# A change to a kernel

A Trainium2 kernel in Tile. Each change is traced through the code before it is run; then its result is given, and at the end why.

## The inputs

From the reference program:

~~~python
kernel_name = 'mk_seq_preln_d2_jaxref_r8_3889a9'
~~~

The reference program's inputs, by name, type and shape:

~~~text
L0_attn_x: float32 [4, 512, 256]
L0_attn_w_project: float32 [768, 256]
L0_attn_w_out: float32 [256, 256]
L0_ffn_router_w: float32 [2048, 256]
L0_ffn_router_b: float32 [2048]
L0_ffn_expert_w: float32 [8, 256, 256]
L0_ffn_expert_b: float32 [8, 256]
L1_attn_w_qkv: float32 [3072, 256]
L1_attn_w_proj: float32 [256, 2048]
L1_ffn_gate_W_packed: int32 [2048, 128]
L1_ffn_gate_scales: float32 [2048, 8]
L1_ffn_up_W_packed: int32 [2048, 128]
L1_ffn_up_scales: float32 [2048, 8]
L1_ffn_down_W_packed: int32 [256, 1024]
L1_ffn_down_scales: float32 [256, 64]
~~~

## The kernel

This version passes the check below. Parts that the changes do not touch are left out, as marked.

~~~python
from contextlib import ExitStack
import concourse.bass as bass
import concourse.tile as tile
from concourse import mybir
from concourse._compat import with_exitstack
from concourse.masks import make_identity
F32 = mybir.dt.float32
BF16 = mybir.dt.bfloat16
I32 = mybir.dt.int32
AF = mybir.ActivationFunctionType
ALU = mybir.AluOpType
AX = mybir.AxisListType
PSUM = bass.MemoryType.PSUM
P = 128
HID = 256
NS, NB = 4, 512
NT = 16
NC = 4
NBLK = 4
EPS = 1e-5
NEG = -1.0e30
NH0 = 16
NE = 8
NKV, HPK = 4, 4
# ... lines 25 to 27 left out
def tile_transformer(
# ... lines 29 to 35 left out
    expert_w: bass.AP,
    w_qkv: bass.AP,
    w_proj: bass.AP,
    gate_w: bass.AP,
    gate_s: bass.AP,
    up_w: bass.AP,
    up_s: bass.AP,
    down_w: bass.AP,
    down_s: bass.AP,
    out: bass.AP,
):
# ... lines 47 to 62 stand in the diff
    )
    fold8 = const.tile([P, 8], F32, name="fold8")
    nc.vector.tensor_reduce(
        fold8, ident.rearrange("p (t b) -> p b t", b=8), AX.X, ALU.add
# ... lines 67 to 78 stand in the diff
        rs = small.tile([P, 4], F32, tag="ln_rs", name=f"ln_rs{j}")
        xn = pool.tile([P, 4, HID], F32, tag="xn", name=f"xn{j}")
        for t in range(4):
            nc.vector.bn_stats(st[:, t, :], xres[:, 4 * j + t, :])
            nc.vector.bn_aggr(mv[:, t, :], st[:, t, :])
        nc.scalar.activation(rs, mv[:, :, 1], AF.Sqrt, bias=eps_t)
        nc.vector.reciprocal(rs, rs)
        for t in range(4):
            src, dst = xres[:, 4 * j + t, :], xn[:, t, :]
            if deinterleave:
                src = src.rearrange("p (k two) -> p two k", two=2)
                dst = dst.rearrange("p (two k) -> p two k", two=2)
            nc.vector.tensor_scalar(
                dst, src, mv[:, t, 0:1], rs[:, t : t + 1], ALU.subtract, ALU.mult
            )
        return xn
    def transposed(xn, hc, ps_pool, tag, name):
        ps = ps_pool.tile([P, 4, P], F32, tag=tag, name=name)
        for t in range(4):
            nc.tensor.transpose(ps[:, t, :], xn[:, t, hc * P : (hc + 1) * P], ident)
        return ps
    def normed_T(j, pool, small, ps_pool, tag, deinterleave=False, out_pool=None):
        xn = layernorm(j, pool, small, deinterleave)
        xT = (out_pool or pool).tile([P, 2, 512], F32, tag="xT", name=f"xT{j}")
        for hc in range(2):
            ps = transposed(xn, hc, ps_pool, tag, f"xT_ps{j}_{hc}")
            nc.scalar.copy(xT[:, hc, :], ps.rearrange("p t q -> p (t q)"))
# ... lines 106 to 159 stand in the diff
        nc.gpsimd.memset(later, 0.0)
        nc.gpsimd.affine_select(
# ... lines 162 to 390 stand in the diff
        sc = pool.tile(shape, F32, tag="dq_s", name=f"dq_s{n}")
        nc.sync.dma_start(out=wi, in_=packed)
        for b in range(8):
            nc.sync.dma_start(out=sc[16 * b : 16 * b + 16], in_=scales(b))
        for half, dst in enumerate((low, high)):
            mi = pool.tile(shape, I32, tag="dq_m", name=f"dq_m{n}_{half}")
            si = pool.tile(shape, I32, tag="dq_i", name=f"dq_i{n}_{half}")
            a = pool.tile(shape, F32, tag="dq_a", name=f"dq_a{n}_{half}")
            b_ = pool.tile(shape, F32, tag="dq_b", name=f"dq_b{n}_{half}")
            if half:
# ... lines 401 to 423 left out
    with ExitStack() as l1:
        wb = l1.enter_context(tc.tile_pool(name="w_l1", bufs=1))
        wqkv = wb.tile([P, 2, NKV, HPK + 2, P], F32, name="wqkv")
        for hc in range(2):
            nc.sync.dma_start(out=wqkv[:, hc], in_=w_qkv[hc * P : (hc + 1) * P])
        wpj = wb.tile([P, NKV * HPK, HID], F32, name="wpj")
        nc.sync.dma_start(out=wpj, in_=w_proj.rearrange("(e p) h -> p e h", p=P))
        c1 = l1.enter_context(tc.tile_pool(name="l1_1", bufs=1))
# ... lines 432 to 519 stand in the diff
            xT = normed_T(j, c1, c1, ps_mm, "mm")
            v = c1.tile([P, 4, NKV, P], F32, tag="v", name=f"v{j}")
            for t in range(4):
                ps = ps_mm.tile([P, 512], F32, tag="mm", name=f"v1_ps{j}_{t}")
                for hc in range(2):
                    nc.tensor.matmul(
                        ps, lhsT=xT[:, hc, t * P : (t + 1) * P], rhs=wqkv[:, hc, :, HPK + 1, :],
                        start=hc == 0, stop=hc == 1,
                    )
                nc.scalar.copy(v[:, t].rearrange("p k d -> p (k d)"), ps)
            state[j] = xT, v, []
        def probs(j, kv):
            xT, _, _ = state[j]
            n = f"{j}_{kv}"
            qT = c1.tile([P, HPK, 512], F32, tag="qT", name=f"qT{n}")
            kT = c1.tile([P, 512], F32, tag="kT", name=f"kT1_{n}")
            for h in range(HPK + 1):
                ps = ps_mm.tile([P, 512], F32, tag="mm", name=f"qk1_ps{n}_{h}")
# ... lines 538 to 543 left out
            ps = ps_mm.tile([P, 4, HPK, 32], F32, tag="mm", name=f"s_{n}")
            for t in range(4):
                for c in range(NC):
                    at = t * P + 32 * c
# ... lines 548 to 556 left out
            sc = c2.tile([P, 16, 4], F32, tag="sc", name=f"sc{n}")
# ... lines 558 to 561 left out
            mx = c2.tile([P, 16], F32, tag="mx", name=f"mx1_{n}")
# ... lines 563 to 576 left out
        def mix(j, kv, pr):
            _, v, ys = state[j]
            if not kv:
                for i in range(2):
                    ys.append(ps_y.tile([P, 2, HID], F32, tag=f"y{i}", name=f"o1_{j}_{i}"))
# ... lines 582 to 592 left out
            avs = [
                ps_mm.tile([P, 4, HPK, 32], F32, tag="mm", name=f"a_{n}_{c}") for c in range(NC)
# ... lines 595 to 602 left out
            oq = oT.rearrange("p h (t c q) -> p c t h q", c=NC, q=32)
            for c in range(NC):
                nc.scalar.copy(oq[:, c], avs[c])
            last = kv == NKV - 1
            for t in range(4):
# ... lines 608 to 614 left out
                if last and t % 2:
                    both = xres[:, 4 * j + t - 1 : 4 * j + t + 1, :]
                    nc.vector.tensor_tensor(both, both, ys[t // 2], ALU.add)
        pending = None
        def attention_part(j, kv):
            nonlocal pending
            if kv == 0:
                if pending is not None:
                    mix(*pending)
                    pending = None
                start_block(j)
            pr = probs(j, kv)
# ... lines 627 to 649 stand in the diff
        d3 = f1.enter_context(tc.tile_pool(name="f1_3", bufs=3))
        ps_gu = f1.enter_context(tc.tile_pool(name="f1_gu", bufs=2, space=PSUM))
        ps_x = f1.enter_context(tc.tile_pool(name="f1_x", bufs=2, space=PSUM))
        ps_o = f1.enter_context(tc.tile_pool(name="f1_o", bufs=2, space=PSUM))
        wd = wd_p.tile([P, NJ, 2, HID], F32, name="wd")
        def inner(j):
            xT = normed_T(j, d2, d2, ps_x, "x", deinterleave=True)
            it = d2.tile([P, NJ, 2, 512], F32, tag="it", name=f"it{j}")
            for jj in range(NJ):
# ... lines 659 to 664 left out
                for par in range(2):
# ... lines 666 to 675 left out
                    th = d3.tile([P, 512], F32, tag="th", name=f"th_{n}")
# ... lines 677 to 680 left out
                    nc.vector.scalar_tensor_tensor(th, th, 1.0, gp, ALU.add, ALU.mult)
                    nc.vector.scalar_tensor_tensor(
                        it[:, jj, par, :], th, 0.5, up, ALU.mult, ALU.mult
                    )
            return it
        def down(j, it):
            for t in range(4):
                ps = ps_o.tile([P, HID], F32, tag="o", name=f"y_{j}_{t}")
                for c in range(2 * NJ):
                    nc.tensor.matmul(
                        ps, lhsT=it[:, c // 2, c % 2, t * P : (t + 1) * P],
# ... lines 692 to 700 stand in the diff
            if pending is not None:
                down(*pending)
            pending = (j, it)
        down(*pending)
def kernel(**inputs):
    import numpy as np
    import concourse.bacc as bacc
    from concourse.bass_utils import run_bass_kernel_spmd
    a = {k: np.asarray(v) for k, v in inputs.items()}
    def inner_units(m):
# ... lines 711 to 717 stand in the diff
        "bias": np.concatenate(
            [
                a["L0_ffn_router_b"].reshape(HID, NE).T.reshape(4, 512),
                a["L0_ffn_expert_b"].reshape(4, 512),
            ]
        ),
        "expert_w": a["L0_ffn_expert_w"].transpose(2, 0, 1),
        "w_qkv": a["L1_attn_w_qkv"].T.reshape(HID, NKV, HPK + 2, P),
        "w_proj": a["L1_attn_w_proj"].T,
        "gate_w": inner_units(a["L1_ffn_gate_W_packed"].T),
        "gate_s": inner_units(a["L1_ffn_gate_scales"].T).reshape(8, 2048),
        "up_w": inner_units(a["L1_ffn_up_W_packed"].T),
        "up_s": inner_units(a["L1_ffn_up_scales"].T).reshape(8, 2048),
        "down_w": a["L1_ffn_down_W_packed"].T.reshape(NJ, P, HID),
        "down_s": a["L1_ffn_down_scales"].T.reshape(NJ, 8, HID),
    }
    nc = bacc.Bacc("TRN2", target_bir_lowering=False, num_devices=1)
    arrays, args = {}, []
    for name, m in laid.items():
        m = np.ascontiguousarray(m)
        arrays[f"in_{name}"] = m
        args.append(
            nc.dram_tensor(
# ... lines 741 to 748 stand in the diff
~~~

## The check

Each version is built for the chip and then run in the instruction-level simulator with its race detector on. The run must end, and the outputs must be finite and agree with the reference within bounds. A version can fail by a data race, a semaphore race, a deadlock, NaN or inf, wrong values, a read of memory that it has not written, or a refusal by the build. The simulator fills memory that was never written with NaN and refuses most reads of bytes that still belong to an earlier tile. Tile gives a tile its slot at its first write; tiles of one tag take their slots in the order in which the code first writes them, while other ready work may be reordered; a deadlock over slots is found when the kernel is built. The race detector takes semaphore waits and drains, with what follows from them, as order. Queue order serves between TensorE's matmuls and transposes, except in the row-tile case below; on another engine it does not order a compute instruction's write after an earlier compute instruction's read, whatever the distance. It also counts as data races, when nothing orders them, two engines on one PSUM bank and 32-partition quadrant, reads included; two matmuls from different row tiles of one tiling mode into one bank and quadrant; and two Pool instructions in which different Q7 cores both read or both write the same 16 partitions, the cores being counted from each operand's start partition. A wait on an engine's compute instruction covers its earlier compute instructions. Most reads of SBUF or PSUM bytes last written under another tensor's name are refused, padding included.

## Change 1, to the kernel above

~~~diff
--- before.py
+++ after.py
@@ -47,16 +47,17 @@
     nc = tc.nc
     const = ctx.enter_context(tc.tile_pool(name="const", bufs=1))
     xres = const.tile([P, NT, HID], F32, name="xres")
-    def x_rows(dram, s, c, j):
-        rows = dram[s, j * P : (j + 1) * P, :].rearrange("(t c b) h -> c b t h", c=NC, b=8)
-        return rows[c]
-    def x_band(s, c, j):
-        at = 32 * c + 8 * s
-        return xres[at : at + 8, 4 * j : 4 * j + 4, :]
+    def load_x(j):
+        nc.sync.dma_start(
+            out=xres[:, 4 * j : 4 * j + 4, :], in_=x[:, 4 * j : 4 * j + 4, :]
+        )
+    load_x(0)
     ident = const.tile([P, P], F32, name="ident")
     make_identity(nc, ident)
     eps_t = const.tile([P, 1], F32, name="eps_t")
     nc.vector.memset(eps_t, EPS)
+    half_t = const.tile([P, 1], F32, name="half_t")
+    nc.vector.memset(half_t, 0.5)
     mask32 = const.tile([P, 32], F32, name="mask32")
     nc.vector.tensor_reduce(
         mask32, ident.rearrange("p (t b) -> p b t", b=32), AX.X, ALU.add
@@ -67,12 +68,16 @@
     )
     mask8 = const.tile([P, NS, 8], F32, name="mask8")
     nc.vector.tensor_copy(mask8, fold8.unsqueeze(1).to_broadcast([P, NS, 8]))
+    dn = ctx.enter_context(ExitStack())
+    ps_dn = dn.enter_context(tc.tile_pool(name="dn", bufs=2, space=PSUM))
     w_ffn0 = ctx.enter_context(ExitStack())
     wa = w_ffn0.enter_context(tc.tile_pool(name="w_ffn0", bufs=1, side="right"))
     rw = wa.tile([P, 2, NE, HID], F32, name="rw")
     ew = wa.tile([P, 2, NE, HID], F32, name="ew")
     bp = wa.tile([P, 512], BF16, name="bp")
     sel = wa.tile([P, 8, P], BF16, name="sel")
+    b1 = w_ffn0.enter_context(tc.tile_pool(name="f0_1", bufs=1, side="right"))
+    b2 = w_ffn0.enter_context(tc.tile_pool(name="f0_2", bufs=2, side="right"))
     def layernorm(j, pool, small, deinterleave=False):
         st = small.tile([P, 4, 6], F32, tag="ln_st", name=f"ln_st{j}")
         mv = small.tile([P, 4, 2], F32, tag="ln_mv", name=f"ln_mv{j}")
@@ -106,54 +111,131 @@
         return xT
     def add_residual(g, ps):
         nc.vector.tensor_tensor(xres[:, g, :], xres[:, g, :], ps, ALU.add)
+    xTs = {}
+    def dense(ps, g, w, pair, bias_at):
+        nc.tensor.matmul(
+            ps, lhsT=sel[:, bias_at + pair, :], rhs=bp, start=True, stop=False
+        )
+        xT = xTs[g // 4]
+        for hc in range(2):
+            nc.tensor.matmul(
+                ps, lhsT=xT[:, hc, (g % 4) * P : (g % 4 + 1) * P],
+                rhs=w[:, hc, 2 * pair : 2 * pair + 2, :].rearrange("p e o -> p (e o)"),
+                start=False, stop=hc == 1,
+            )
+    blocks_done = []
+    logits = {}
+    def router_pair(g, pair):
+        if not pair:
+            if g % 4 == 0:
+                assert g // 4 in blocks_done
+                xTs[g // 4] = normed_T(g // 4, b1, b2, ps_dn, "dn", out_pool=b2)
+            logits[g] = b2.tile([P, NE, HID], F32, tag="lg", name=f"lg{g}")
+        ps = ps_dn.tile([P, 512], F32, tag="dn", name=f"lg_ps{g}_{pair}")
+        dense(ps, g, rw, pair, 0)
+        nc.scalar.copy(
+            logits[g][:, 2 * pair : 2 * pair + 2, :].rearrange("p e o -> p (e o)"), ps
+        )
+    def top2(g):
+        d = logits.pop(g)
+        tt, stt = nc.vector.tensor_tensor, nc.vector.scalar_tensor_tensor
+        hi4 = b1.tile([P, 4, HID], F32, tag="hi4", name=f"hi4_{g}")
+        lo4 = b1.tile([P, 4, HID], F32, tag="lo4", name=f"lo4_{g}")
+        m2 = b1.tile([P, HID], F32, tag="m2", name=f"m2_{g}")
+        gap = b1.tile([P, HID], F32, tag="gap", name=f"gap_{g}")
+        th = b1.tile([P, HID], F32, tag="th", name=f"th_{g}")
+        w1 = b1.tile([P, HID], F32, tag="w1", name=f"w1_{g}")
+        c1 = b2.tile([P, NE], F32, tag="c1", name=f"c1_{g}")
+        c2 = b2.tile([P, NE], F32, tag="c2", name=f"c2_{g}")
+        tt(hi4, d[:, 0:4], d[:, 4:8], ALU.max)
+        tt(lo4, d[:, 0:4], d[:, 4:8], ALU.min)
+        yield True
+        lo2, hi2 = lo4[:, 0:2], lo4[:, 2:4]
+        tt(lo2, lo2, lo4[:, 2:4], ALU.max)
+        tt(hi2, hi4[:, 0:2], hi4[:, 2:4], ALU.max)
+        tt(hi4[:, 0:2], hi4[:, 0:2], hi4[:, 2:4], ALU.min)
+        tt(lo2, lo2, hi4[:, 0:2], ALU.max)
+        tt(gap, hi2[:, 0], hi2[:, 1], ALU.min)
+        tt(m2, lo2[:, 0], lo2[:, 1], ALU.max)
+        tt(m2, m2, gap, ALU.max)
+        tt(gap, hi2[:, 0], hi2[:, 1], ALU.max)
+        tt(gap, gap, m2, ALU.subtract)
+        nc.scalar.activation(th, gap, AF.Tanh, scale=0.5)
+        nc.scalar.activation(w1, th, AF.Identity, bias=half_t, scale=0.5)
+        yield True
+        tt(d, d, m2.unsqueeze(1).to_broadcast([P, NE, HID]), ALU.subtract)
+        left = gap
+        nc.vector.tensor_scalar(left, gap, 0.0, 1.0, ALU.is_equal, ALU.add)
+        tt(left, left, th, ALU.subtract)
+        for e in range(NE):
+            take = b2.tile([P, HID], F32, tag="take", name=f"take_{g}_{e}")
+            stt(
+                take, d[:, e], 0.0, left, ALU.is_equal, ALU.min, accum_out=c2[:, e : e + 1]
+            )
+            if e < NE - 1:
+                tt(left, left, take, ALU.subtract)
+            junk = b2.tile([P, HID], BF16, tag="junk", name=f"junk_{g}_{e}")
+            stt(junk, d[:, e], 0.0, w1, ALU.is_gt, ALU.mult, accum_out=c1[:, e : e + 1])
+            if e == 3:
+                yield True
+        stt(c1, c2, 0.5, c1, ALU.mult, ALU.add)
+        weights[g] = c1
+        yield True
+    weights = {}
+    def expert_pair(g, pair):
+        c = weights[g]
+        ps = ps_dn.tile([P, 2, HID], F32, tag="dn", name=f"eo{g}_{pair}")
+        dense(ps.rearrange("p e o -> p (e o)"), g, ew, pair, 4)
+        for i in range(2):
+            e = 2 * pair + i
+            nc.vector.scalar_tensor_tensor(
+                xres[:, g, :], ps[:, i], c[:, e : e + 1], xres[:, g, :], ALU.mult, ALU.add
+            )
+    def expert_pieces():
+        for pair in range(4):
+            router_pair(0, pair)
+            yield True
+        for g in range(NT):
+            steps = top2(g)
+            for pair in range(4):
+                next(steps)
+                if g + 1 < NT:
+                    router_pair(g + 1, pair)
+                yield True
+            for pair in range(4):
+                expert_pair(g, pair)
+                yield True
+    pieces = expert_pieces()
     with ExitStack() as l0:
         w0 = l0.enter_context(tc.tile_pool(name="w_l0", bufs=1))
         a1 = l0.enter_context(tc.tile_pool(name="l0_1", bufs=1))
         a2 = l0.enter_context(tc.tile_pool(name="l0_2", bufs=2))
-        a6 = l0.enter_context(tc.tile_pool(name="l0_6", bufs=6))
-        ps_sc = l0.enter_context(tc.tile_pool(name="l0_sc", bufs=3, space=PSUM))
-        ps_mm = l0.enter_context(tc.tile_pool(name="l0_mm", bufs=1, space=PSUM))
-        ps_av = l0.enter_context(tc.tile_pool(name="l0_av", bufs=1, space=PSUM))
-        xs = a1.tile([P, NS, 4, HID], F32, name="xs")
+        a3 = l0.enter_context(tc.tile_pool(name="l0_3", bufs=3))
+        ps_sc = l0.enter_context(tc.tile_pool(name="l0_sc", bufs=2, space=PSUM))
+        ps_mm = l0.enter_context(tc.tile_pool(name="l0_mm", bufs=2, space=PSUM))
         wp = w0.tile([P, 2, 768], F32, name="wp")
-        for s in range(NS):
-            eng = nc.scalar if s % 2 else nc.sync
-            for half in range(2):
-                eng.dma_start(
-                    out=xs[:, s, 2 * half : 2 * half + 2, :],
-                    in_=x[s].rearrange("(j p) h -> p j h", p=P)[:, 2 * half : 2 * half + 2],
-                )
-            if s == 0:
-                for hc in range(2):
-                    nc.gpsimd.dma_start(
-                        out=wp[:, hc, :], in_=w_project[hc * P : (hc + 1) * P, :]
-                    )
-        wo = w0.tile([P, 4, HID], F32, name="wo")
-        wq = w0.tile([P, 2, NH0, 32], F32, name="wq")
-        wk = w0.tile([P, 2, NH0, 32], F32, name="wk")
-        nc.gpsimd.memset(wq, 0.0)
-        nc.gpsimd.memset(wk, 0.0)
-        nc.gpsimd.memset(wo, 0.0)
-        for j in range(4):
-            nc.sync.dma_start(
-                out=wo[32 * j : 32 * j + 16, :, :],
-                in_=w_out.rearrange("(g j d) o -> j d g o", j=4, d=16)[j],
-            )
-        for j in range(NBLK):
-            for c in range(NC):
-                for s in range(NS):
-                    nc.sync.dma_start(out=x_band(s, c, j), in_=x_rows(x, s, c, j))
         for hc in range(2):
-            nc.sync.dma_start(out=rw[:, hc], in_=router_w[hc * P : (hc + 1) * P])
-        for hc in range(2):
-            nc.sync.dma_start(out=ew[:, hc], in_=expert_w[hc * P : (hc + 1) * P])
-        quads = ident.rearrange("p (j d) -> p j d", d=32)
-        shift_row = w0.tile([P, 1], F32, name="shift_row")
-        nc.vector.tensor_reduce(
-            shift_row, quads[:, :, 0:1].rearrange("p j d -> p d j"), AX.X, ALU.add
-        )
-        den_col = w0.tile([P, 4], F32, name="den_col")
-        nc.gpsimd.tensor_copy(den_col, quads[:, :, 16])
+            eng = nc.sync if hc else nc.scalar
+            eng.dma_start(out=wp[:, hc, :], in_=w_project[hc * P : (hc + 1) * P, :])
+        wo = w0.tile([P, 2, HID], F32, name="wo")
+        shift_row = mask32[:, 0:1]
+        kall = w0.tile([P, 4, NBLK, NS, P], F32, name="kall")
+        qsb = [w0.tile([P, 2, NS, P], F32, name=f"qs{i}") for i in range(4)]
+        maxes = [w0.tile([P, 4, 4, 32], F32, name=f"mx{i}") for i in range(2)]
+        va = w0.tile([P, NBLK * NS * NH0 * 17 + 15], F32, name="va")
+        per_block = NS * NH0 * 17
+        def blank(j):
+            eng = nc.vector if not j else nc.gpsimd
+            eng.tensor_copy(
+                kall[:, :, j].rearrange("p g s q -> p g (s q)"),
+                shift_row.unsqueeze(1).to_broadcast([P, 4, 512]),
+            )
+            to = va.shape[1] if j == NBLK - 1 else (j + 1) * per_block
+            eng.memset(va[:, j * per_block : to], 1.0)
+        blank(0)
+        for i in range(2):
+            nc.gpsimd.memset(qsb[i], 0.0)
+            nc.gpsimd.memset(maxes[i], 0.0)
         ident_h = w0.tile([P, P], BF16, name="ident_h")
         nc.gpsimd.tensor_copy(ident_h, ident)
         later = w0.tile([P, P], BF16, name="later")
@@ -162,229 +244,292 @@
             out=later, in_=later, compare_op=ALU.is_ge, fill=NEG,
             base=0, pattern=[[-1, P]], channel_multiplier=1,
         )
-        maxes, values_of = [], []
-        for i in range(2):
-            m = w0.tile([P, 4, 4, 32], F32, name=f"mx{i}")
-            nc.gpsimd.memset(m, 0.0)
-            maxes.append(m)
-        for i in range(2):
-            va = w0.tile([P, 4, NH0, 32], F32, name=f"va{i}")
-            nc.gpsimd.memset(va[:, :, :, 16:32], 0.0)
-            nc.gpsimd.memset(va[:, :, :, 16:17], 1.0)
-            values_of.append(va)
-        bs = a1.tile([P, 512], F32, name="bs")
-        br = a1.tile([P, 512], F32, name="br")
-        bh = a1.tile([P, 512], BF16, name="bh")
-        nc.gpsimd.memset(bs, 0.0)
-        nc.gpsimd.memset(bp, 0.0)
-        for i in range(3):
-            nc.sync.dma_start(out=bs[32 * i : 32 * i + 8, :], in_=bias)
-        nc.gpsimd.tensor_copy(bh, bs)
-        nc.gpsimd.tensor_copy(bp[0:32], bh[0:32])
-        nc.gpsimd.tensor_tensor(br, bs, bh, ALU.subtract)
-        nc.gpsimd.tensor_copy(bh, br)
-        nc.gpsimd.tensor_copy(bp[32:64], bh[32:64])
-        nc.gpsimd.tensor_tensor(br, br, bh, ALU.subtract)
-        nc.gpsimd.tensor_copy(bp[64:96], br[64:96])
-        for i in range(8):
-            nc.gpsimd.tensor_copy(sel[:, i, :], mask32[:, i : i + 1].to_broadcast([P, P]))
-        aT = a1.tile([P, 4, NT * NC, NS, 8], F32, name="aT")
-        st = a1.tile([P, 16, 6], F32, name="st")
-        mv = a1.tile([P, 16, 2], F32, name="mv")
-        rs = a1.tile([P, 16], F32, name="rs")
-        def statistics(s0, s1):
-            for s in range(s0, s1):
-                for t in range(4):
-                    nc.vector.bn_stats(st[:, 4 * s + t, :], xs[:, s, t, :])
-                    nc.vector.bn_aggr(mv[:, 4 * s + t, :], st[:, 4 * s + t, :])
-            r = rs[:, 4 * s0 : 4 * s1]
-            nc.scalar.activation(r, mv[:, 4 * s0 : 4 * s1, 1], AF.Sqrt, bias=eps_t)
-            nc.vector.reciprocal(r, r)
-        xTs = {}
-        def sequence(s):
-            xT = a2.tile([P, 2, 512], F32, tag="xT0", name=f"xT0_{s}")
-            for t in range(4):
-                i = 4 * s + t
-                nc.vector.tensor_scalar(
-                    xs[:, s, t, :], xs[:, s, t, :], mv[:, i, 0:1], rs[:, i : i + 1],
-                    ALU.subtract, ALU.mult,
-                )
-            ps = ps_sc.tile([P, 2, 4, P], F32, tag="sc", name=f"x0_ps{s}")
+        nc.gpsimd.memset(qsb[2], 0.0)
+        nc.gpsimd.memset(qsb[3], 0.0)
+        def biases():
+            bs = a2.tile([P, 512], F32, tag="stage", name="bs")
+            br = a2.tile([P, 512], F32, tag="stage", name="br")
+            bh = a2.tile([P, 512], BF16, tag="oq", name="bh")
+            nc.gpsimd.memset(bs, 0.0)
+            nc.gpsimd.memset(bp, 0.0)
+            for i in range(3):
+                nc.sync.dma_start(out=bs[32 * i : 32 * i + 8, :], in_=bias)
+            nc.gpsimd.tensor_copy(bh, bs)
+            nc.gpsimd.tensor_copy(bp[0:32], bh[0:32])
+            nc.gpsimd.tensor_tensor(br, bs, bh, ALU.subtract)
+            nc.gpsimd.tensor_copy(bh, br)
+            nc.gpsimd.tensor_copy(bp[32:64], bh[32:64])
+            nc.gpsimd.tensor_tensor(br, br, bh, ALU.subtract)
+            nc.gpsimd.tensor_copy(bp[64:96], br[64:96])
+            for i in range(8):
+                nc.gpsimd.tensor_copy(sel[:, i, :], mask32[:, i : i + 1].to_broadcast([P, P]))
+        def load_pair(w, dram, n):
+            hc, e = divmod(n, 4)
+            nc.sync.dma_start(
+                out=w[:, hc, 2 * e : 2 * e + 2],
+                in_=dram[hc * P : (hc + 1) * P, 2 * e : 2 * e + 2],
+            )
+        def project(j, xT, half, i):
+            at = 256 * i + 128 * half
+            ps = ps_mm.tile([P, 512], F32, tag="mm", name=f"qk_ps{j}_{half}_{i}")
             for hc in range(2):
-                for t in range(4):
-                    nc.tensor.transpose(
-                        ps[:, hc, t, :], xs[:, s, t, hc * P : (hc + 1) * P], ident
-                    )
-            nc.scalar.copy(xT[:, 0, :], ps[:, 0].rearrange("p t q -> p (t q)"))
-            nc.vector.tensor_copy(xT[:, 1, :], ps[:, 1].rearrange("p t q -> p (t q)"))
-            xTs[s] = xT
-            va = values_of[s % 2]
-            for c in range(0, 4, 2):
-                ps = ps_mm.tile([P, 2, HID], F32, tag="mm", name=f"v_ps{s}_{c}")
-                for i in range(2):
-                    for hc in range(2):
-                        nc.tensor.matmul(
-                            ps[:, i], lhsT=xT[:, hc, (c + i) * P : (c + i + 1) * P],
-                            rhs=wp[:, hc, 512:768], start=hc == 0, stop=hc == 1,
-                        )
-                nc.scalar.copy(
-                    va[:, c : c + 2, :, 0:16], ps.rearrange("p c (h d) -> p c h d", d=16)
-                )
-        unit = {}
-        def project(u):
-            s, g = divmod(u, 4)
-            q0 = a2.tile([P, 512], F32, tag="q0", name=f"q0_{u}")
-            kT = a2.tile([P, 512], F32, tag="kT", name=f"kT_{u}")
-            qa = a2.tile([P, 512], F32, tag="qa", name=f"qa_{u}")
-            ps = ps_sc.tile([P, 2, 512], F32, tag="sc", name=f"qk_ps{u}")
-            for i, w in enumerate((wq, wk)):
+                nc.tensor.matmul(
+                    ps, lhsT=wp[:, hc, at : at + P],
+                    rhs=xT[:, hc].rearrange("p s q -> p (s q)"), start=hc == 0, stop=hc == 1,
+                )
+            stage = a2.tile([P, 512], F32, tag="stage", name=f"stage{j}_{half}_{i}")
+            nc.scalar.copy(stage, ps)
+            for r in range(8):
+                h = 32 * (r % 4)
+                if i:
+                    to = kall[h + 1 : h + 17, 2 * half + r // 4, j]
+                else:
+                    to = qsb[(2 * j + half) % 4][h + 1 : h + 17, r // 4]
+                nc.sync.dma_start(
+                    out=to.rearrange("p s q -> p (s q)"), in_=stage[16 * r : 16 * r + 16]
+                )
+        def values(j, xT, s):
+            ps = ps_mm.tile([P, 2, HID], F32, tag="mm", name=f"v_ps{j}_{s}")
+            for i in range(2):
                 for hc in range(2):
                     nc.tensor.matmul(
-                        ps[:, i],
-                        lhsT=w[:, hc, 4 * g : 4 * g + 4, :].rearrange("p h d -> p (h d)"),
-                        rhs=xTs[s][:, hc, :], start=hc == 0, stop=hc == 1,
-                    )
-            nc.scalar.copy(q0, ps[:, 0])
-            nc.scalar.activation(kT, ps[:, 1], AF.Identity, bias=shift_row)
-            unit[u] = q0, kT, qa, {}
-        def greatest(u, i):
-            q0, kT, qa, _ = unit[u]
-            nk = (i + 1) * P
-            tiles = []
-            for pair in range(2):
-                ps = ps_sc.tile([P, 2, 512], F32, tag="sc", name=f"s1_{u}_{i}_{pair}")
-                tiles.append(ps)
+                        ps[:, i], lhsT=xT[:, hc, s + i], rhs=wp[:, hc, 512:768],
+                        start=hc == 0, stop=hc == 1,
+                    )
+            at = j * per_block
+            to = va[:, at : at + per_block].rearrange("p (s h d) -> p s h d", s=NS, d=17)
+            nc.scalar.copy(
+                to[:, s : s + 2, :, 0:16], ps.rearrange("p s (h d) -> p s h d", d=16)
+            )
+        def prepare(j):
+            xn = layernorm(j, a1, a1)
+            yield True
+            xT = a1.tile([P, 2, NS, P], F32, tag="xT0", name=f"xT0_{j}")
+            for hc in range(2):
+                ps = transposed(xn, hc, ps_mm, "mm", f"x0_ps{j}_{hc}")
+                nc.scalar.copy(
+                    xT[:, hc].rearrange("p s (g b) -> p s g b", b=8),
+                    ps.rearrange("p t q -> p (t q)").rearrange(
+                        "p (g s b) -> p s g b", s=NS, b=8
+                    ),
+                )
+                yield True
+            for half in range(2):
+                for i in range(2):
+                    project(j, xT, half, i)
+                    yield True
+            for s in (0, 2):
+                values(j, xT, s)
+                yield True
+        batches = []
+        for j in range(NBLK):
+            n = (4, 2, 1, 1)[j]
+            for s in range(NS):
+                batches += [(j, s, range(g, g + n)) for g in range(0, 4, n)]
+        NBT = len(batches)
+        open_scores = {}
+        def queries(j, g):
+            return qsb[(2 * j + g // 2) % 4][:, g % 2]
+        def greatest(n):
+            j, s, gs = batches[n]
+            nk = (j + 1) * P
+            tiles = [
+                ps_sc.tile([P, 2, 512], F32, tag="sc", name=f"s1_{n}_{pair}")
+                for pair in range(2)
+            ]
+            for b, g in enumerate(gs):
+                for h in range(4):
+                    r = slice(32 * h, 32 * h + 32)
+                    nc.tensor.matmul(
+                        tiles[h // 2][:, h % 2, b * nk : (b + 1) * nk].rearrange(
+                            "p (c k) -> p c k", k=P
+                        ),
+                        lhsT=queries(j, g)[r, s], rhs=kall[r, g, : j + 1, s, :],
+                        start=b == 0, stop=False,
+                    )
+            open_scores[n] = tiles
+        def mask(n):
+            j, s, gs = batches[n]
+            nk, nb = (j + 1) * P, len(gs)
+            tiles = open_scores.pop(n)
+            for ps in tiles:
                 for h in range(2):
-                    r = 32 * (2 * pair + h)
-                    nc.tensor.matmul(
-                        ps[:, h, :nk], lhsT=q0[r : r + 32, i * P : (i + 1) * P],
-                        rhs=kT[r : r + 32, :nk], start=True, stop=False,
-                    )
+                    for b in range(nb):
+                        to = b * nk + j * P
+                        nc.tensor.matmul(
+                            ps[:, h, to : to + P], lhsT=ident_h, rhs=later,
+                            start=False, stop=b == nb - 1,
+                        )
             for pair, ps in enumerate(tiles):
-                for h in range(2):
-                    nc.tensor.matmul(
-                        ps[:, h, nk - P : nk], lhsT=ident_h, rhs=later, start=False, stop=True
-                    )
                 nc.vector.tensor_reduce(
-                    maxes[u % 2][:, i, 2 * pair : 2 * pair + 2, 0], ps[:, :, :nk],
-                    AX.X, ALU.max,
-                )
-        def shift(u):
-            q0, kT, qa, _ = unit[u]
-            ps = ps_mm.tile([P, 512], F32, tag="mm", name=f"mxT_{u}")
-            for i in range(4):
+                    maxes[n % 2][:, :nb, 2 * pair : 2 * pair + 2, 0].rearrange("p b h -> p h b"),
+                    ps[:, :, : nb * nk].rearrange("p h (b k) -> p h b k", b=nb), AX.X, ALU.max,
+                )
+        def shift(n):
+            j, s, gs = batches[n]
+            ps = ps_mm.tile([P, 4, P], F32, tag="mm", name=f"mxT_{n}")
+            for b in range(len(gs)):
                 nc.tensor.transpose(
-                    ps[:, i * P : (i + 1) * P],
-                    maxes[u % 2][:, i].rearrange("p h d -> p (h d)"), ident,
-                )
-            nc.vector.tensor_tensor(qa, q0, ps, ALU.subtract)
-        def powers(u, c):
-            q0, kT, qa, pts = unit[u]
-            nq = 512 - c * P
-            tiles = []
-            for pair in range(2):
-                ps = ps_sc.tile([P, 2, 512], F32, tag="sc", name=f"s2_{u}_{c}_{pair}")
-                tiles.append(ps)
-                for h in range(2):
-                    r = 32 * (2 * pair + h)
-                    nc.tensor.matmul(
-                        ps[:, h, :nq], lhsT=kT[r : r + 32, c * P : (c + 1) * P],
-                        rhs=qa[r : r + 32, c * P :], start=True, stop=True,
-                    )
+                    ps[:, b], maxes[n % 2][:, b].rearrange("p h d -> p (h d)"), ident
+                )
+            for b in range(0, len(gs), 2):
+                m = min(2, len(gs))
+                g = gs[b]
+                q = qsb[(2 * j + g // 2) % 4][:, g % 2 : g % 2 + m, s, :]
+                nc.vector.tensor_tensor(q, q, ps[:, b : b + m], ALU.subtract)
+        powers_of = {}
+        def powers(n):
+            j, s, gs = batches[n]
+            nk, nb = (j + 1) * P, len(gs)
+            tiles = [
+                ps_sc.tile([P, 2, 512], F32, tag="sc", name=f"s2_{n}_{pair}")
+                for pair in range(2)
+            ]
+            for b, g in enumerate(gs):
+                for c in range(j + 1):
+                    at = b * nk + c * P
+                    for h in range(4):
+                        r = slice(32 * h, 32 * h + 32)
+                        nc.tensor.matmul(
+                            tiles[h // 2][:, h % 2, at : at + P],
+                            lhsT=kall[r, g, c, s, :], rhs=queries(j, g)[r, s],
+                            start=True, stop=True,
+                        )
+            powers_of[n] = []
             for pair, ps in enumerate(tiles):
-                pt = a6.tile([P, 2, 512], F32, tag="pt", name=f"pt_{u}_{c}_{pair}")
-                nc.scalar.activation(pt[:, :, :nq], ps[:, :, :nq], AF.Exp, scale=0.25)
+                pt = a3.tile([P, 2, 512], F32, tag="pt", name=f"pt_{n}_{pair}")
+                nc.scalar.activation(
+                    pt[:, :, : nb * nk], ps[:, :, : nb * nk], AF.Exp, scale=0.25
+                )
+                last = pt[:, :, : nb * nk].rearrange("p h (b k) -> p h b k", b=nb)[
+                    :, :, :, j * P :
+                ]
+                pattern = [[0, 2], [0, nb], [1, P]]
+                if nb == 1:
+                    last, pattern = last[:, :, 0], [[0, 2], [1, P]]
                 nc.gpsimd.affine_select(
-                    out=pt[:, :, :P], in_=pt[:, :, :P], compare_op=ALU.is_ge, fill=0.0,
-                    base=0, pattern=[[0, 2], [1, P]], channel_multiplier=-1,
-                )
-                pts[c, pair] = pt
+                    out=last, in_=last, compare_op=ALU.is_ge, fill=0.0,
+                    base=0, pattern=pattern, channel_multiplier=-1,
+                )
+                powers_of[n].append(pt)
         avs_of = {}
-        def mixed(u, c):
-            s, g = divmod(u, 4)
-            _, _, _, pts = unit[u]
-            nq = 512 - c * P
-            if c == 0:
-                avs_of[u] = ps_av.tile([P, 512], F32, tag="av", name=f"av_{u}")
-            av = avs_of[u]
-            for r in range(4):
-                nc.tensor.matmul(
-                    av[32 * r : 32 * r + 32, c * P :],
-                    lhsT=values_of[s % 2][:, c, 4 * g + r, :],
-                    rhs=pts[c, r // 2][:, r % 2, :nq], start=c == 0, stop=c == 3,
-                )
-            if c == 3:
-                avs = a6.tile([P, 512], F32, tag="avs", name=f"avs_{u}")
-                nc.scalar.copy(avs, av)
-                avs_of[u] = avs
-        def normalise(s):
-            ps = ps_mm.tile([P, 4, 4, 4], F32, tag="mm", name=f"den_{s}")
+        def mixed(n):
+            j, s, gs = batches[n]
+            nb = len(gs)
+            av = ps_mm.tile([P, 4, P], F32, tag="mm", name=f"av_{n}")
+            for b, g in enumerate(gs):
+                for c in range(j + 1):
+                    for r in range(4):
+                        at = c * per_block + (s * NH0 + 4 * g + r) * 17
+                        of = (b * (j + 1) + c) * P
+                        nc.tensor.matmul(
+                            av[32 * r : 32 * r + 32, b], lhsT=va[:, at : at + 32],
+                            rhs=powers_of[n][r // 2][:, r % 2, of : of + P],
+                            start=b == 0 and c == 0, stop=b == nb - 1 and c == j,
+                        )
+            del powers_of[n]
+            if gs[0] == 0:
+                avs_of[j, s] = a2.tile([P, 4, P], F32, tag="avs", name=f"avs_{j}_{s}")
+            nc.scalar.copy(avs_of[j, s][:, gs[0] : gs[0] + nb], av[:, :nb])
+        aTs = {}
+        def divided(j, s):
+            avs = avs_of.pop((j, s))
+            ps = ps_mm.tile([P, NH0, 32], F32, tag="mm", name=f"av_T{j}_{s}")
             for g in range(4):
-                for i in range(4):
-                    nc.tensor.matmul(
-                        ps[:, g, i], lhsT=avs_of[4 * s + g][:, i * P : (i + 1) * P],
-                        rhs=den_col, start=True, stop=True,
-                    )
-            rden = a2.tile([P, 4, 4, 4], F32, tag="rden", name=f"rden_{s}")
-            nc.vector.reciprocal(rden, ps)
-            for g in range(4):
-                wide = a2.tile([P, 4, 4, 32], F32, tag="wide", name=f"wide_{s}_{g}")
-                nc.gpsimd.tensor_copy(
-                    wide.rearrange("p i h d -> p (i h) d"),
-                    rden[:, g].rearrange("p i h -> p (i h)").unsqueeze(2)
-                    .to_broadcast([P, 16, 32]),
-                )
-                ps = ps_mm.tile([P, 4, P], F32, tag="mm", name=f"rdT_{s}_{g}")
-                for i in range(4):
-                    nc.tensor.transpose(
-                        ps[:, i], wide[:, i].rearrange("p h d -> p (h d)"), ident
-                    )
-                nc.vector.tensor_tensor(
-                    aT[:, g, :, s, :],
-                    avs_of[4 * s + g].rearrange("p (g b) -> p g b", b=8),
-                    ps.rearrange("p i (g b) -> p (i g) b", b=8), ALU.mult,
-                )
-        statistics(0, 1)
-        for i, w in enumerate((wq, wk)):
-            for hc in range(2):
-                nc.vector.tensor_copy(
-                    w[:, hc, :, 1:17],
-                    wp[:, hc, i * 256 : (i + 1) * 256].rearrange("p (h d) -> p h d", d=16),
-                )
-        sequence(0)
-        statistics(1, 4)
-        project(0)
-        for i in range(4):
-            greatest(0, i)
-        shift(0)
-        project(1)
-        for u in range(4 * NS):
-            s, g = divmod(u, 4)
-            if g == 1 and s + 1 < NS:
-                sequence(s + 1)
-            for i in range(4):
-                if u + 1 < 4 * NS:
-                    greatest(u + 1, i)
-                powers(u, i)
-                if i:
-                    mixed(u, i - 1)
-                if i == 1 and g == 0 and s:
-                    normalise(s - 1)
-            if u + 1 < 4 * NS:
-                shift(u + 1)
-            mixed(u, 3)
-            if u + 2 < 4 * NS:
-                project(u + 2)
-        normalise(NS - 1)
-        for t in range(NT):
-            ps = ps_sc.tile([P, 2, 512], F32, tag="sc", name=f"o0_{t}")[:, 0, :HID]
-            for g in range(4):
-                nc.tensor.matmul(
-                    ps, lhsT=aT[:, g, NC * t : NC * t + NC].rearrange("p c s b -> p (c s b)"),
-                    rhs=wo[:, g, :],
-                    start=g == 0, stop=g == 3,
-                )
-            add_residual(t, ps)
+                nc.tensor.transpose(
+                    ps[:, 4 * g : 4 * g + 4].rearrange("p h d -> p (h d)"), avs[:, g], ident
+                )
+            rden = a2.tile([P, NH0], F32, tag="rden", name=f"rden_{j}_{s}")
+            nc.vector.reciprocal(rden, ps[:, :, 16])
+            oq = a2.tile([P, NH0, 16], F32, tag="oq", name=f"oq_{j}_{s}")
+            nc.vector.tensor_tensor(
+                oq, ps[:, :, 0:16], rden.unsqueeze(2).to_broadcast([P, NH0, 16]), ALU.mult
+            )
+            yield True
+            if not s:
+                aTs[j] = a1.tile([P, 2, 16, NS, 8], F32, tag="aT", name=f"aT{j}")
+            ps = ps_mm.tile([P, 2, P], F32, tag="mm", name=f"oq_T{j}_{s}")
+            for k in range(2):
+                nc.tensor.transpose(
+                    ps[:, k], oq[:, 8 * k : 8 * k + 8].rearrange("p h d -> p (h d)"), ident
+                )
+            nc.scalar.copy(aTs[j][:, :, :, s, :], ps.rearrange("p k (g b) -> p k g b", b=8))
+            yield True
+            if s == NS - 1:
+                yield from attended(j)
+        def attended(j):
+            for t in (0, 2):
+                ps = ps_mm.tile([P, 2, HID], F32, tag="mm", name=f"o0_{j}_{t}")
+                for i in range(2):
+                    for k in range(2):
+                        nc.tensor.matmul(
+                            ps[:, i],
+                            lhsT=aTs[j][:, k, 4 * (t + i) : 4 * (t + i) + 4].rearrange(
+                                "p g s b -> p (g s b)"
+                            ),
+                            rhs=wo[:, k, :], start=k == 0, stop=k == 1,
+                        )
+                both = xres[:, 4 * j + t : 4 * j + t + 2, :]
+                nc.vector.tensor_tensor(both, both, ps, ALU.add)
+                yield True
+            blocks_done.append(j)
+        load_x(1)
+        for piece in prepare(0):
+            pass
+        nc.sync.dma_start(out=wo, in_=w_out.rearrange("(k p) o -> p k o", p=P))
+        blank(1)
+        greatest(0)
+        mask(0)
+        done = []
+        owed = 0.0
+        for n in range(NBT):
+            j, s, gs = batches[n]
+            new = not n or batches[n - 1][0] != j
+            if new:
+                inputs = prepare(j + 1) if j + 1 < NBLK else iter(())
+                rate = 9 / (2 * sum(b[0] == j for b in batches) - 3)
+                due = 0.0
+            if n + 1 < NBT:
+                if batches[n + 1][0] != j:
+                    for piece in inputs:
+                        pass
+                greatest(n + 1)
+            shift(n)
+            if n + 1 < NBT:
+                mask(n + 1)
+            for slot in range(2):
+                if slot:
+                    powers(n)
+                if done and next(done[0], None) is None:
+                    done.pop(0)
+                due += rate
+                while due >= 1.0:
+                    due -= 1.0
+                    next(inputs, None)
+                if blocks_done:
+                    owed += (0, 1.0, 0.8, 0.8)[j]
+                while owed >= 1.0:
+                    owed -= 1.0
+                    next(pieces)
+            if n:
+                mixed(n - 1)
+                if batches[n - 1][2][-1] == 3:
+                    done.append(divided(*batches[n - 1][:2]))
+            if n < 8:
+                w, dram = (rw, router_w) if n < 4 else (ew, expert_w)
+                load_pair(w, dram, 2 * n % 8)
+                load_pair(w, dram, 2 * n % 8 + 1)
+            if n == 0:
+                biases()
+            if n in (3, 7):
+                blank((n + 1) // 4 + 1)
+            if n in (4, 8):
+                load_x(n // 4 + 1)
+        mixed(NBT - 1)
+        done.append(divided(*batches[NBT - 1][:2]))
+        for results in done:
+            for piece in results:
+                pass
     def dequant(pool, n, packed, scales, low, high):
         shape = list(low.shape)
         wi = pool.tile(shape, I32, tag="dq_w", name=f"dq_w{n}")
@@ -432,88 +577,6 @@
         c2 = l1.enter_context(tc.tile_pool(name="l1_2", bufs=2))
         ps_mm = l1.enter_context(tc.tile_pool(name="l1_mm", bufs=4, space=PSUM))
         ps_y = l1.enter_context(tc.tile_pool(name="l1_y", bufs=1, space=PSUM))
-        ps_o = l1.enter_context(tc.tile_pool(name="f0_o", bufs=2, space=PSUM))
-        f0 = l1.enter_context(ExitStack())
-        b1 = f0.enter_context(tc.tile_pool(name="f0_1", bufs=1, side="right"))
-        b2 = f0.enter_context(tc.tile_pool(name="f0_2", bufs=2, side="right"))
-        xTs = {}
-        def dense(ps, g, w, pair, bias_at):
-            nc.tensor.matmul(
-                ps, lhsT=sel[:, bias_at + pair, :], rhs=bp, start=True, stop=False
-            )
-            xT = xTs[g // 4]
-            for hc in range(2):
-                nc.tensor.matmul(
-                    ps, lhsT=xT[:, hc, (g % 4) * P : (g % 4 + 1) * P],
-                    rhs=w[:, hc, 2 * pair : 2 * pair + 2, :].rearrange("p e o -> p (e o)"),
-                    start=False, stop=hc == 1,
-                )
-        def router(g):
-            if g % 4 == 0:
-                xTs[g // 4] = normed_T(g // 4, b1, b2, ps_mm, "mm", out_pool=b2)
-            lg = b2.tile([P, NE, HID], F32, tag="lg", name=f"lg{g}")
-            for pair in range(4):
-                ps = ps_mm.tile([P, 512], F32, tag="mm", name=f"lg_ps{g}_{pair}")
-                dense(ps, g, rw, pair, 0)
-                nc.scalar.copy(
-                    lg[:, 2 * pair : 2 * pair + 2, :].rearrange("p e o -> p (e o)"), ps
-                )
-            return lg
-        def top2(g, d):
-            tt, stt = nc.vector.tensor_tensor, nc.vector.scalar_tensor_tensor
-            hi4 = b1.tile([P, 4, HID], F32, tag="hi4", name=f"hi4_{g}")
-            lo4 = b1.tile([P, 4, HID], F32, tag="lo4", name=f"lo4_{g}")
-            hi2 = b1.tile([P, 2, HID], F32, tag="hi2", name=f"hi2_{g}")
-            lo2 = b1.tile([P, 2, HID], F32, tag="lo2", name=f"lo2_{g}")
-            m2 = b1.tile([P, HID], F32, tag="m2", name=f"m2_{g}")
-            gap = b1.tile([P, HID], F32, tag="gap", name=f"gap_{g}")
-            w1 = b1.tile([P, HID], F32, tag="w1", name=f"w1_{g}")
-            w2 = b1.tile([P, HID], F32, tag="w2", name=f"w2_{g}")
-            tt(hi4, d[:, 0:4], d[:, 4:8], ALU.max)
-            tt(lo4, d[:, 0:4], d[:, 4:8], ALU.min)
-            tt(hi2, hi4[:, 0:2], hi4[:, 2:4], ALU.max)
-            tt(hi4[:, 0:2], hi4[:, 0:2], hi4[:, 2:4], ALU.min)
-            tt(lo2, lo4[:, 0:2], lo4[:, 2:4], ALU.max)
-            tt(lo2, lo2, hi4[:, 0:2], ALU.max)
-            tt(gap, hi2[:, 0], hi2[:, 1], ALU.min)
-            tt(m2, lo2[:, 0], lo2[:, 1], ALU.max)
-            tt(m2, m2, gap, ALU.max)
-            tt(gap, hi2[:, 0], hi2[:, 1], ALU.max)
-            tt(gap, gap, m2, ALU.subtract)
-            nc.scalar.activation(w1, gap, AF.Sigmoid)
-            nc.scalar.activation(w2, gap, AF.Sigmoid, scale=-1.0)
-            tt(d, d, m2.unsqueeze(1).to_broadcast([P, NE, HID]), ALU.subtract)
-            left = b1.tile([P, HID], F32, tag="left", name=f"left_{g}")
-            nc.vector.tensor_scalar(left, gap, 0.0, None, ALU.is_equal)
-            stt(left, w2, 2.0, left, ALU.mult, ALU.add)
-            c1 = b2.tile([P, NE], F32, tag="c1", name=f"c1_{g}")
-            c2 = b2.tile([P, NE], F32, tag="c2", name=f"c2_{g}")
-            for e in range(NE):
-                take = b2.tile([P, HID], F32, tag="take", name=f"take_{g}_{e}")
-                stt(
-                    take, d[:, e], 0.0, left, ALU.is_equal, ALU.min, accum_out=c2[:, e : e + 1]
-                )
-                if e < NE - 1:
-                    tt(left, left, take, ALU.subtract)
-                junk = b2.tile([P, HID], BF16, tag="junk", name=f"junk_{g}_{e}")
-                stt(junk, d[:, e], 0.0, w1, ALU.is_gt, ALU.mult, accum_out=c1[:, e : e + 1])
-            stt(c1, c2, 0.5, c1, ALU.mult, ALU.add)
-            return c1
-        def experts(g, c):
-            for pair in range(4):
-                ps = ps_o.tile([P, 2, HID], F32, tag="o", name=f"eo{g}_{pair}")
-                dense(ps.rearrange("p e o -> p (e o)"), g, ew, pair, 4)
-                for i in range(2):
-                    e = 2 * pair + i
-                    nc.vector.scalar_tensor_tensor(
-                        xres[:, g, :], ps[:, i], c[:, e : e + 1], xres[:, g, :],
-                        ALU.mult, ALU.add,
-                    )
-        logits = {0: router(0)}
-        def expert_tile(g):
-            if g + 1 < NT:
-                logits[g + 1] = router(g + 1)
-            experts(g, top2(g, logits.pop(g)))
         seen = mask8.rearrange("p s b -> p (s b)").unsqueeze(1).to_broadcast([P, 16, 32])
         state = {}
         def start_block(j):
@@ -627,23 +690,28 @@
             if pending is not None:
                 mix(*pending)
             pending = (j, kv, pr)
-        for k in range(NBLK):
-            for i in range(4):
-                if k:
-                    attention_part(k - 1, i)
-                expert_tile(4 * k + i)
-        f0.close()
+        def some_pieces(n):
+            for _ in range(n):
+                next(pieces, None)
+        some_pieces(8)
+        for j in range(2):
+            for kv in range(NKV):
+                attention_part(j, kv)
+                some_pieces(9)
+        assert next(pieces, None) is None
         w_ffn0.close()
         wc = ctx.enter_context(tc.tile_pool(name="w_ffn1", bufs=1, side="right"))
         wg = wc.tile([P, 2, NJ, 2, P], F32, name="wg")
         wu = wc.tile([P, 2, NJ, 2, P], F32, name="wu")
         dq = l1.enter_context(tc.tile_pool(name="l1_dq", bufs=2))
-        for kv in range(NKV):
-            attention_part(NBLK - 1, kv)
-            for q in (2 * kv, 2 * kv + 1):
+        for j in range(2, NBLK):
+            for kv in range(NKV):
+                attention_part(j, kv)
+                q = NKV * (j - 2) + kv
                 dequant_in(dq, "g", gate_w, gate_s, wg, q)
                 dequant_in(dq, "u", up_w, up_s, wu, q)
         mix(*pending)
+    dn.close()
     with ExitStack() as f1:
         wd_p = f1.enter_context(tc.tile_pool(name="f1_w", bufs=1))
         d2 = f1.enter_context(tc.tile_pool(name="f1_2", bufs=2))
@@ -692,9 +760,9 @@
                         rhs=wd[:, c // 2, c % 2, :], start=c == 0, stop=c == 2 * NJ - 1,
                     )
                 add_residual(4 * j + t, ps)
-            for c in range(NC):
-                for s in range(NS):
-                    nc.sync.dma_start(out=x_rows(out, s, c, j), in_=x_band(s, c, j))
+            nc.sync.dma_start(
+                out=out[:, 4 * j : 4 * j + 4, :], in_=xres[:, 4 * j : 4 * j + 4, :]
+            )
         pending = None
         for j in range(NBLK):
             it = inner(j)
@@ -711,7 +779,8 @@
         m = m.reshape(*m.shape[:-1], NJ, P, 2)
         return np.swapaxes(m, -1, -2)
     laid = {
-        "x": a["L0_attn_x"],
+        "x": a["L0_attn_x"].reshape(NS, NT, NC, 8, HID).transpose(2, 0, 3, 1, 4)
+        .reshape(P, NT, HID),
         "w_project": a["L0_attn_w_project"].T,
         "w_out": a["L0_attn_w_out"].T,
         "router_w": a["L0_ffn_router_w"].reshape(HID, NE, HID).transpose(2, 1, 0),
@@ -741,8 +810,9 @@
                 f"in_{name}", m.shape, mybir.dt.from_np(m.dtype), kind="ExternalInput"
             ).ap()
         )
-    args.append(nc.dram_tensor("out_0", (NS, NB, HID), F32, kind="ExternalOutput").ap())
+    args.append(nc.dram_tensor("out_0", (P, NT, HID), F32, kind="ExternalOutput").ap())
     with tile.TileContext(nc) as tc:
         tile_transformer(tc, *args)
     r = run_bass_kernel_spmd(nc, [arrays], core_ids=[0])
-    return r.results[0]["out_0"]
+    o = np.asarray(r.results[0]["out_0"]).reshape(NC, NS, 8, NT, HID)
+    return np.ascontiguousarray(o.transpose(1, 3, 0, 2, 4)).reshape(NS, NB, HID)
~~~

### Trace

1. Hunks in order.
 - Setup: `x_rows`/`x_band` become `load_x(j)`, one DMA into `xres[:, 4j:4j+4]`; `load_x(0)` is issued. `half_t` is new. Pool `dn` takes 2 PSUM banks; `f0_1`/`f0_2` open early, on the right.
 - Router, top2 and experts become the generator `expert_pieces`, with PSUM from `dn`.
 - Layer 0 attention is rewritten: `kall`, `qsb[4]`, `va`, `maxes[2]`, `batches`, `prepare(j)`, and a loop over n with slots. Tags are `sc` (2 tiles of 2 banks) and `mm` (2 banks).
 - Layer 1: the experts' pools go, and `some_pieces` drains the generator. `dn.close()` precedes the FFN.
 - Output and host: one DMA per block, and host transposes.

2. PSUM. Layer 0 uses dn 2 + sc 2×2 + mm 2 = 8 banks. Layer 1 uses dn 2 + mm 4 + y0, y1 = 8. The FFN uses 8. All fit the 8 banks.

3. SBUF in layer 0, bytes per partition, padded to 32.
 - const: 16384+512+32+32+128+32+128 = 17248.
 - wa: 16384+16384+1024+2048 = 35840.
 - b1: hi4, lo4, four 1 KiB tiles, xn = 16384.
 - b2: 2×(4096+8192+1024+512+96+32+32+32+32) = 28096.
 - w0: 6144+2048+32768+16384+4096+17472+512 = 79424.
 - a1: 12448. a2: 2×5184 = 10368. a3: 12288.
 The sum is 212096 against about 212,800, so it fits with about 700 bytes spare.

4. Host layout. `reshape(NS, NT, NC, 8, HID).transpose(2, 0, 3, 1, 4)` puts partition 32c+8s+b against tile t, token 32t+8c+b. The old `x_band` used `32 * c + 8 * s`, so it agrees. The output inverse `reshape(NC, NS, 8, NT, HID).transpose(1, 3, 0, 2, 4)` restores (s, t, c, b).

5. Are row tiles kept apart in `greatest`? Head h goes to `tiles[h // 2][:, h % 2, ...]`, one bank per 32-row tile. Batches b share a bank on disjoint columns with `start=b == 0`; later ones find clear bits and overwrite, as the Trainium skill's PSUM page says of `first_mm`. `mask` then adds full-height matmuls to the diagonal columns. `powers` uses the same bank split, and each of its matmuls is complete alone. No conflict there.

6. `qsb` is reused two blocks later, and its row 32h still holds the old -max. Is the result shifted? Scores get the constant -old per query, the new maximum becomes max-old, and the subtraction leaves -old-(max-old) = -max. The softmax is unchanged.

7. Does `va[:, at : at + 32]` read past what is filled? For block 0, s=3, head 15: at = 63·17 = 1071, and the read ends at 1103, past `per_block` = 1088. `blank(1)` before the loop fills that. Block 1 needs `blank(2)` (end of n=3), used from n=5 on; block 2 needs `blank(3)` (n=7). The last block is filled to `va.shape[1]`. Closed.

8. The order of `prepare(j)` against its feeds. The batch counts are 4, 8, 16, 16, so n=0..3 is j=0 and n=4..11 is j=1. At n=0, `prepare(1)` starts with rate 9/5 = 1.8, after `load_x(1)` and `blank(1)`. It is drained by the time `if batches[n + 1][0] != j` holds, at n=3. Good for block 1.

9. At n=4, `new` is true, so `inputs = prepare(2)`, with `rate = 9 / (2 * 8 - 3)` = 0.692 and `due = 0.0`. Slot 0 gives due 0.692 and no step. Slot 1 gives 1.385, so `while due >= 1.0` runs `next(inputs, None)`, whose first section is `xn = layernorm(j, a1, a1)` with j=2. That traces `nc.vector.bn_stats(st[:, t, :], xres[:, 4 * j + t, :])`, reading `xres[:, 8:12]`. Who wrote those bytes? Only `load_x(0)` (0:4) and `load_x(1)` (4:8) have been traced. `if n in (4, 8): load_x(n // 4 + 1)` comes at the end of the same iteration, after the slot loop: `load_x(2)` follows the read. Nothing else writes tiles 8..11; `attended` has touched at most block 0. So `bn_stats` reads never-written memory.

10. Could scheduling rescue it? The read is traced first, so the later DMA becomes a write after read and is made to wait for the Vector instructions. `xres` already has its slot from `load_x(0)`, so the build has no slot to refuse. The read happens on every schedule. Even a surviving run would then carry NaN through k and v of block 2.

11. Block 3: `prepare(3)` starts at n=12, after `load_x(3)` at n=8. Only block 2 is early.

12. Remaining places, briefly.
 - `load_pair` fills `rw` at n=0..3 and `ew` at n=4..7. `blocks_done` gets 0 near n=8 (14 slots from n=2), so the first router and expert steps follow the loads.
 - About 58 pieces run in layer 0 and 80 follow, against 132, so the final assertion holds.
 - `biases` takes two `stage` slots and one `oq` slot, and it frees them itself.
 - `half_t` is set by memset before `activation(w1, ...)`. 0.5·tanh(gap/2)+0.5 is sigmoid(gap), and `left` = 1+equal-th matches 2·w2+equal.

13. Weighing: space, banks, row tiles and layout hold. One fault is certain: at n=4 slot 1 `layernorm(2)` reads `xres[:, 8:12]` before `load_x(2)` is issued. The forecast is a failure by a read of unwritten memory, with NaN as the nearest alternative label for the same event.

Verdict before the run: it reads memory that it has not written, or goes out of bounds (chance of passing: 4 in 100).

### Result

The version read memory that it had not written, or went out of bounds.

~~~text
RuntimeError: Attempt to read data for sbuf tensor xres_58 (id: 6) accessed memory that's uninitialized
~~~

## Trying a fix

Step 9 found it: the message's `xres_58` is `xres`, whose tiles 8 to 11 `layernorm(2)` reads at n=4 before `load_x(2)`. The load must be traced by the end of n=3, beside `blank(2)`; block 3 moves likewise to n=7.

~~~diff
--- before.py
+++ after.py
@@ -524,6 +524,5 @@
             if n in (3, 7):
                 blank((n + 1) // 4 + 1)
-            if n in (4, 8):
-                load_x(n // 4 + 1)
+                load_x((n + 1) // 4 + 1)
         mixed(NBT - 1)
         done.append(divided(*batches[NBT - 1][:2]))
~~~

At n=3 and n=7 the new index gives 2 and 3, so each load precedes its `prepare`, which starts at n=4 and n=12. Tile then orders `bn_stats` after the DMA. No tile, slot or bank is added, and the build already accepted the allocations. The remaining risk is a second fault hidden behind the stopped run, such as a race or wrong values in the rewritten attention or the interleaved experts; none shows in the printed code. Chance of passing: 86 in 100.

The patched version passed the check.

The pass confirms that the early load closes the fault in the simulator; the patched version was not run on a chip. It cures it, because `bn_stats` now depends on the DMA. For block 2, any place before the step in slot 1 of n=4 would serve, so "by the end of n=3" asks for more than is needed. Block 3's move was not needed, and no run tested it alone. Where the forecast has its `prepare` "starts at n=4 and n=12", n=12 only creates that generator: at 9/29 per slot its first step comes in slot 1 of n=13.

## Why change 1 failed

The deciding rule is Tile's: it takes dependencies in the order in which the code is traced, so a load makes a read wait only if it stands before that read. In the passing kernel all `x_band` loads preceded the unit loop, and layer 0 normalised `xs`. A chip would normalise leftover SBUF bytes into block 2's queries, keys and values, so it is harmed too.

The trace in hindsight. Step 9 decided it. Recounted, the batch counts of step 8, the 212096 bytes of step 3, the 1103 of step 7, and the 14 slots and 58 plus 80 against 132 pieces of step 12 agree with the code. In step 7, block 1's batches read `va` from n=5 on, but the first of their reads to run into block 2's part is in `mixed(11)`, at n=12. Step 11 holds that only block 2 is early; its n=12 is where `prepare(3)` is created, and its first step comes at n=13, so the conclusion stands with more room.

The patched version differs only in where two loads stand, so its pass settles, for the simulator, the doubts on space, banks, row tiles and the final assertion. Step 2's count of 8 banks for the FFN rests on left-out lines: the tiles and tags of `ps_gu` are not printed, so the number is unconfirmed, and the pass shows only that the FFN's banks fit. The trace named no second fault, and none showed.

To carry over. When a load is spread into a loop that also steps a generator, compute the trip and place of the generator's first step that reads the loaded bytes and check that the load's line comes before it in program order, not merely in the same iteration.
